# A change to a kernel

A Trainium2 kernel in raw Bass. Each change is traced through the code before it is run; then its result is given, and at the end why.

## The inputs

The reference program's inputs, by name, type and shape:

~~~text
x: float32 [8, 64, 512]
ctx_4096: float32 [8, 1601, 512]
mask_1x1xSxS2_ff0: float32 [1, 1, 64, 1601]
L0_xattn_q_proj_w: float32 [4096, 512]
L0_xattn_k_proj_w: float32 [1024, 512]
L0_xattn_v_proj_w: float32 [1024, 512]
L0_xattn_o_proj_w: float32 [512, 4096]
L0_xattn_q_norm_w: float32 [128]
L0_xattn_k_norm_w: float32 [128]
L0_attn_in_proj_w: float32 [10304, 512]
L0_attn_conv_weight: float32 [6144, 4]
L0_attn_conv_bias: float32 [6144]
L0_attn_dt_bias: float32 [64]
L0_attn_A_log: float32 [64]
L0_attn_D: float32 [64]
L0_attn_norm_weight: float32 [4096]
L0_attn_out_proj_w: float32 [512, 4096]
L0_ffn_route_w: float32 [8, 512]
L0_ffn_A: float32 [8, 16, 512]
L0_ffn_Bw: float32 [8, 512, 16]
~~~

## The kernel

This version passes the check below. Parts that the changes do not touch are left out, as marked.

~~~python
import concourse.bass as bass
from concourse import mybir
from contextlib import ExitStack
F32 = mybir.dt.float32
F16 = mybir.dt.float16
ALU = mybir.AluOpType
ACT = mybir.ActivationFunctionType
AX = mybir.AxisListType
P = 128
BATCH, TOK, HID = 8, 64, 512
KEYS = 1601
KC = HID // P
HEADS, KV_HEADS, HD = 32, 8, 128
REP = HEADS // KV_HEADS
QC = REP * TOK
KT = -(-KEYS // P)
TAIL = KEYS - (KT - 1) * P
KPAD = KT * P
CH = [(0, 400), (400, 400), (800, 400), (1200, KEYS - 1200)]
NCH = len(CH)
PW = 229
PIECES = [(i, min(PW, KEYS - i)) for i in range(0, KEYS, PW)]
NP = len(PIECES)
EPS = 1e-5
NEG = -3.0e38
S_CTX, S_W = 16.0, 64.0
S_Q = 64.0
S_KV = 16.0
S_SQ = 2.0
P_LN = 6.931471805599453
def wait(eng, sem, value):
    if isinstance(value, int) and value <= 0:
        return
    eng.wait_ge(sem, value)
def row(ap, i):
# ... lines 36 to 42 stand in the diff
        def pb(name, shape):
            return ctx.enter_context(nc.psum_tensor(name, shape, F32))
        def sem(name):
            return ctx.enter_context(nc.semaphore(name))
        U = KV_HEADS
        ctx_h, ctx_l = ctx_parts
        ctx_p = sb("ctx_p", [P, KC, PW], F32)
        w_h, w_l = kv_parts
        k_h = sb("k_h", [P, 2, KPAD], F16)
        k_l = sb("k_l", [P, 2, KPAD], F16)
        sq_f = sb("sq_f", [P, KPAD], F32)
        sq_h = sb("sq_h", [P, KPAD], F16)
        sq_l = sb("sq_l", [P, KPAD], F16)
        pick = sb("pick", [P, 4, KT * 4], F16)
        zr = sb("zr", [P, P], F32)
        v_h = sb("v_h", [P, 2, KT, 2 * HD], F16)
        v_l = sb("v_l", [P, 2, KT, 2 * HD], F16)
        S = sb("S", [P, 2, KT, QC], F32)
        p_h = sb("p_h", [P, 2, KT, QC], F16)
        p_l = sb("p_l", [P, 2, KT, QC], F16)
        mask = sb("mask", [P, KT, TOK], F32)
        qh = sb("qh", [P, 4, QC], F16)
        ql = sb("ql", [P, 4, QC], F16)
        o_st = sb("o_st", [P, 4, QC], F32)
        mx = sb("mx", [P, QC], F32)
        top = sb("top", [P, 2], F32)
        ident = sb("ident", [P, P], F32)
        psum_p = sb("psum_p", [P, QC], F32)
        psum_hl = sb("psum_hl", [P, 2, QC], F16)
        ones_h = sb("ones_h", [P, P], F16)
        z = sb("z", [P, 2, 16], F32)
        rk = sb("rk", [P, 2, 16], F32)
        half = sb("half", [P, 16], F32)
        lnb = sb("lnb", [P, 1], F32)
        pF, pQ = out_proj.acc[0:3], out_proj.acc[3]
        pS = [pb(f"pS{i}", [P, 2, QC]) for i in range(2)]
        pO = [pb(f"pO{i}", [P, 2, QC]) for i in range(2)]
        consts = sem("consts")
        mask_in = sem("mask_in")
        ctx_in = sem("ctx_in")
# ... lines 83 to 89 stand in the diff
        ss_ok = sem("ss_ok")
        zr_ok = sem("zr_ok")
        zt_ok = sem("zt_ok")
        z_ok = sem("z_ok")
        rk_ok = sem("rk_ok")
        s_ok = sem("s_ok")
        s_out = sem("s_out")
        mx_ok = sem("mx_ok")
        idt = sem("idt")
        mt_ok = sem("mt_ok")
        top_ok = sem("top_ok")
        mb_ok = sem("mb_ok")
        sub_ok = sem("sub_ok")
        ph_ok = sem("ph_ok")
        pl_ok = sem("pl_ok")
        sum_ok = sem("sum_ok")
        pv_ok = sem("pv_ok")
        part_ok = sem("part_ok")
        den_ok = sem("den_ok")
        o_ok = sem("o_ok")
        o_stored = out_proj.o_stored
        HALF = [(0, 7), (7, KT)]
        VF = -(-KT // 2)
        LEAD = NCH + 3
        FILLS = U * NCH + U // 2 * VF
        def slot(s, i):
            return LEAD + (2 * NCH + VF) * (s // 2) + (NCH + VF - 3) * (s % 2) + i
        def keys_done(b, s):
            return FILLS * b + (slot(s - 1, NCH) if s else NCH)
        def values_done(b, s):
            return FILLS * b + slot(s - s % 2, NCH + VF - 3)
        CTX_USED = slot(U - 2, NCH + 4)
        def loop(eng, body):
            for b in range(NB):
# ... lines 124 to 128 left out
        def is_last(b):
            return isinstance(b, int) and b == NB - 1
# ... lines 131 to 157 left out
        def _(sp):
            sp.wait_ge(consts, 5)
            sp.dma_start(mask[:, 0:KT - 1, :], maskT[0:(KT - 1) * P, :].rearrange("(t p) q -> p t q", p=P)).then_inc(mask_in, 16)
            sp.dma_start(mask[0:TAIL, KT - 1, :], maskT[(KT - 1) * P:KEYS, :]).then_inc(mask_in, 16)
            def load_ctx(b, n):
                c0, w = PIECES[n]
                wait(sp, ctx_lo, NP * (b - 1) + n)
                sp.dma_start(ctx_p[:, :, 0:w], row(ctxT, b)[:, c0:c0 + w].rearrange("(k p) c -> p k c", p=P)).then_inc(ctx_in, 16)
            def load_q(b, s):
                cols = slice(s * QC, (s + 1) * QC)
                sp.dma_start(qh[:, s % 4, :], row(q_hi, b)[:, cols]).then_inc(q_in[s % 4], 16)
                sp.dma_start(ql[:, s % 4, :], row(q_lo, b)[:, cols]).then_inc(q_in[s % 4], 16)
            for stored, groups in zip(q_stored, (HEADS // 8, HEADS // 8 - 1, 1)):
                sp.wait_ge(stored, 32 * groups)
            for s in range(4):
                load_q(0, s)
            def store_pair(b, q):
# ... lines 175 to 177 left out
                dst = o_dram[b] if isinstance(b, int) else o_dram.rearrange("b p n -> (b p) n")[bass.ds(b * P, P)]
                sp.dma_start(dst[:, c], o_st[:, 2 * h:2 * h + 2, :].rearrange("p u q -> p (u q)")).then_inc(o_stored[h], 16)
            def body(b, par):
                last = is_last(b)
                for s in range(U):
                    if s < NP and not last:
                        load_ctx(b + 1, s)
                    if last and s == 4:
                        sp.wait_ge(proj, FILLS * (b - 1) + CTX_USED)
                        sp.wait_ge(o_stored[0], 16 * (2 * b + 1))
                        out_proj.load(sp, 0)
                    if last and s == 6:
                        out_proj.load(sp, 1)
                    if last and s == 7:
                        sp.wait_ge(proj, keys_done(b, s))
                        out_proj.load(sp, 2)
                        out_proj.load(sp, 3)
# ... lines 195 to 202 left out
            store_pair(NB - 1, U // 2 - 1)
        @block.tensor
        def _(pe):
            def split3(out, a, b, first, final):
                for j, (x, y) in enumerate(((a[0], b[0]), (a[0], b[1]), (a[1], b[0]))):
                    mm = pe.matmul(out, x, y, start=first and j == 0, stop=final and j == 2)
                return mm
            def key_fill(n, at, nb, par, head, i):
                wait(pe, fill_lo, n - 2)
                if head == 0 and i == 0:
                    wait(pe, ctx_lo, NP * nb)
                c0, w = CH[i]
                cols = slice(head * HD, (head + 1) * HD)
                for k in range(KC):
                    mm = split3(pF[at % 3][:, 0:w], (w_h[:, 0, k, cols], w_l[:, 0, k, cols]),
                                (ctx_h[par][:, k, c0:c0 + w], ctx_l[par][:, k, c0:c0 + w]), k == 0, k == KC - 1)
                mm.then_inc(proj, 1)
            def value_fill(n, at, par, job, f):
                wait(pe, fill_lo, n - 2)
                pair = job % (U // 2)
                cols = slice(pair * 2 * HD, (pair + 1) * 2 * HD)
                for t in range(2 * f, min(2 * f + 2, KT)):
                    m = min(P, KEYS - t * P)
                    for k in range(KC):
                        mm = split3(pF[at % 3][0:m, (t % 2) * 256:(t % 2) * 256 + 256],
                                    (ctx_h[par][:, k, t * P:t * P + m], ctx_l[par][:, k, t * P:t * P + m]),
                                    (w_h[:, 1, k, cols], w_l[:, 1, k, cols]), k == 0, k == KC - 1)
                mm.then_inc(proj, 1)
            def scores(b, s, p):
# ... lines 232 to 237 left out
                for t in range(2 * p, min(2 * p + 2, KT)):
                    kk = slice(t * P, (t + 1) * P)
                    mm = split3(bank[:, t % 2, :], (k_h[:, s % 2, kk], k_l[:, s % 2, kk]),
                                (qh[:, s % 4, :], ql[:, s % 4, :]), True, True)
                mm.then_inc(s_ok, 1)
            def squares(b, s):
                u = U * b + s
                wait(pe, fill_hi, keys_done(b, s))
                wait(pe, sql_ok, NCH * (u + 1))
                wait(pe, z_ok, u)
                for n, part in enumerate((sq_h, sq_l)):
                    for t in range(KT):
                        c = t % 4
                        mm = pe.matmul(pQ[32 * c:32 * c + 32, 0:P], pick[:, t // 4, 0:32], part[:, t * P:(t + 1) * P],
                                       start=n == 0 and t < 4, stop=n == 1 and t >= KT - 4)
                mm.then_inc(ss_ok, 1)
            def turn_squares(b, s):
                wait(pe, zr_ok, U * b + s + 1)
                pe.transpose(pQ[:, P:2 * P], zr[:, :], ident[:, :]).then_inc(zt_ok, 1)
# ... lines 257 to 259 left out
                wait(pe, o_ok, 2 * (u - 1))
                for h in range(2):
                    mm = pe.transpose(pO[s % 2][:, 1, h * P:(h + 1) * P], mx[:, h * P:(h + 1) * P], ident[:, :])
                mm.then_inc(mt_ok, 1)
            def spread_maxima(b, s):
                wait(pe, top_ok, U * b + s + 1)
                for h in range(2):
                    mm = pe.transpose(pO[s % 2][:, 1, h * P:(h + 1) * P], top[:, h:h + 1].to_broadcast([P, P]), ident[:, :])
                mm.then_inc(mb_ok, 1)
            def values(b, s):
                u = U * b + s
                wait(pe, fill_lo, values_done(b, s))
                wait(pe, o_ok, 2 * (u - 1))
                bank = pO[s % 2]
                hv = slice((s % 2) * HD, (s % 2) * HD + HD)
                for t in range(KT):
                    for h in range(2):
                        if t == HALF[h][0]:
                            wait(pe, ph_ok, 4 * u + 2 * h + 2)
                            wait(pe, pl_ok, 2 * u + h + 1)
                    mm = split3(bank[:, 0, :], (v_h[:, (s // 2) % 2, t, hv], v_l[:, (s // 2) % 2, t, hv]),
                                (p_h[:, s % 2, t, :], p_l[:, s % 2, t, :]), t == 0, t == KT - 1)
                mm.then_inc(pv_ok, 1)
            def denominators(b, s):
# ... lines 284 to 290 stand in the diff
            pe.wait_ge(consts, 5)
            pe.wait_ge(idt, 2)
            squares(0, 0)
            turn_squares(0, 0)
            def body(b, par):
                for s in range(U):
                    ahead = not (is_last(b) and s == U - 1)
                    nb, head = b + (s + 1) // U, (s + 1) % U
                    earlier = before(b, s, 1)
                    def keys(i):
                        if ahead:
                            key_fill(FILLS * b + slot(s, i), slot(s, i), nb, (par + (s + 1) // U) % 2, head, i)
                    def vals(i):
                        if ahead and i < len(value_jobs(s)):
                            job, f = value_jobs(s)[i]
                            value_fill(FILLS * b + slot(s, NCH + i), slot(s, NCH + i), (par + job // (U // 2)) % 2, job, f)
                    def vals_earlier(i):
                        if earlier and i < len(value_jobs((s - 1) % U)):
                            eb, es = earlier
                            job, f = value_jobs(es)[i]
                            value_fill(FILLS * eb + slot(es, NCH + i), slot(es, NCH + i), (par - (1 if s == 0 else 0) + job // (U // 2)) % 2, job, f)
                    scores(b, s, 0)
                    vals_earlier(2)
                    scores(b, s, 1)
# ... lines 315 to 321 left out
                    if not ahead:
                        pe.wait_ge(fill_lo, FILLS * NB)
                        out_proj.multiply(pe, 0, (0, 1))
# ... lines 325 to 327 left out
                    if not ahead:
                        pe.wait_ge(z_ok, U * NB)
                        out_proj.multiply(pe, 0, (2, 3))
# ... lines 331 to 335 left out
                    if not ahead:
                        out_proj.multiply(pe, 1, (0,))
# ... lines 338 to 345 left out
            denominators(NB - 1, U - 2)
            out_proj.multiply(pe, 1, (1, 2, 3))
            values(NB - 1, U - 1)
            denominators(NB - 1, U - 1)
        @block.scalar
        def _(act):
            def ctx_split(b, par, n):
                c0, w = PIECES[n]
                if n == 0:
                    wait(act, proj, FILLS * (b - 2) + CTX_USED)
                wait(act, ctx_in, 16 * (NP * (b - 1) + n + 1))
                act.activation(ctx_h[par][:, :, c0:c0 + w], ctx_p[:, :, 0:w], ACT.Copy, scale=S_CTX).then_inc(ctx_hi, 1)
            def key_fill(n, at, nb, head, i):
                u = U * nb + head
                c0, w = CH[i]
                bank = pF[at % 3]
                wait(act, proj, n + 1)
                if i == 0:
                    wait(act, s_ok, 7 * (u - 1))
                act.activation(k_h[:, head % 2, c0:c0 + w], bank[:, 0:w], ACT.Copy, scale=S_KV / (S_CTX * S_W))
                if i == 0:
                    wait(act, ss_ok, u)
                act.activation(sq_f[:, c0:c0 + w], bank[:, 0:w], ACT.Square, scale=S_SQ / (S_CTX * S_W))
                act.activation(sq_h[:, c0:c0 + w], bank[:, 0:w], ACT.Square, scale=S_SQ / (S_CTX * S_W)).then_inc(fill_hi, 1)
            def value_fill(n, at, b, job, f):
                wait(act, proj, n + 1)
# ... lines 372 to 378 left out
            def gather_squares(b, s):
                wait(act, ss_ok, U * b + s + 1)
                act.activation(zr[:, :], pQ[:, 0:P], ACT.Copy, scale=(S_KV * S_Q / S_SQ) ** 2).then_inc(zr_ok, 1)
# ... lines 382 to 392 left out
            for i in range(NCH):
                key_fill(i, i, 0, 0, i)
            for f in range(3):
                value_fill(NCH + f, NCH + f, 0, 0, f)
            gather_squares(0, 0)
            def body(b, par):
                last = is_last(b)
                for s in range(U):
# ... lines 401 to 406 left out
                    def vals(i):
                        if ahead and i < len(value_jobs(s)):
                            job, f = value_jobs(s)[i]
                            value_fill(FILLS * b + slot(s, NCH + i), slot(s, NCH + i), b, job, f)
                    def vals_earlier(i):
                        if earlier and i < len(value_jobs((s - 1) % U)):
                            eb, es = earlier
                            job, f = value_jobs(es)[i]
                            value_fill(FILLS * eb + slot(es, NCH + i), slot(es, NCH + i), eb, job, f)
# ... lines 416 to 427 left out
                    if last and s in (5, 6):
                        out_proj.high(act, s - 5)
# ... lines 430 to 437 left out
            high(NB - 1, U - 1, 0)
            exponentials(NB - 1, U - 1, 1)
            high(NB - 1, U - 1, 1)
        @block.vector
        def _(dve):
# ... lines 443 to 456 left out
            def ctx_split(b, par, n):
                c0, w = PIECES[n]
                wait(dve, ctx_hi, NP * (b - 1) + n + 1)
                dve.scalar_tensor_tensor(out=ctx_l[par][:, :, c0:c0 + w], in0=ctx_p[:, :, 0:w], scalar=S_CTX,
                                         in1=ctx_h[par][:, :, c0:c0 + w], op0=ALU.mult, op1=ALU.subtract).then_inc(ctx_lo, 1)
            def key_fill(n, at, head, i):
                c0, w = CH[i]
                dve.wait_ge(fill_hi, n + 1)
                dve.scalar_tensor_tensor(out=k_l[:, head % 2, c0:c0 + w], in0=pF[at % 3][:, 0:w], scalar=S_KV / (S_CTX * S_W),
                                         in1=k_h[:, head % 2, c0:c0 + w], op0=ALU.mult, op1=ALU.subtract).then_inc(fill_lo, 1)
# ... lines 467 to 474 left out
            def norms(b, s):
                wait(dve, zt_ok, U * b + s + 1)
                dve.tensor_scalar(z[:, s % 2, :].rearrange("p (j c) -> p c j", c=4), pQ[:, P:2 * P].rearrange("p (c x) -> p c x", c=4)[:, :, 0:4], (S_KV * S_Q) ** 2 * HD * EPS, None, ALU.add).then_inc(z_ok, 1)
# ... lines 478 to 515 left out
            for i in range(NCH):
                key_fill(i, i, 0, i)
            for f in range(3):
                value_fill(NCH + f, NCH + f, 0, f)
            dve.wait_ge(mask_in, 32)
            def body(b, par):
                last = is_last(b)
                for s in range(U):
# ... lines 524 to 528 left out
                    def vals_earlier(i):
                        if earlier and i < len(value_jobs((s - 1) % U)):
                            eb, es = earlier
                            job, f = value_jobs(es)[i]
                            value_fill(FILLS * eb + slot(es, NCH + i), slot(es, NCH + i), job, f)
# ... lines 534 to 557 left out
                    if last and s in (5, 6):
                        out_proj.low(dve, s - 5)
                    subtract(b, s, 0)
            loop(dve, body)
            subtract(NB - 1, U - 1, 1)
            output(NB - 1, U - 2)
            dve.wait_ge(sum_ok, 5 * (U * NB - 1))
            for h in range(2):
                low(dve, NB - 1, U - 1, h)
            total(dve, NB - 1, U - 1)
            output(NB - 1, U - 1)
        @block.gpsimd
        def _(pool):
            def low_squares(n, b, s, i):
                u = U * b + s
                c0, w = CH[i]
# ... lines 574 to 576 left out
                pool.tensor_tensor(sq_l[:, c0:c0 + w], sq_f[:, c0:c0 + w], sq_h[:, c0:c0 + w], ALU.subtract).then_inc(sql_ok, 1)
# ... lines 578 to 584 left out
            for i in range(NCH):
# ... lines 586 to 611 left out
TT = BATCH * TOK // P
ND = BATCH * TOK
# ... lines 614 to 623 left out
def split3(pe, out, a, b, first, final):
    for j, (x, y) in enumerate(((a[0], b[0]), (a[0], b[1]), (a[1], b[0]))):
        mm = pe.matmul(out, x, y, start=first and j == 0, stop=final and j == 2)
    return mm
class LayerNorm:
    def __init__(self, nc, ctx, tag, x, ident, eps, banks, out):
# ... lines 630 to 635 left out
        self.moments, self.std, self.rstd, self.normed, self.turned, self.done = [
            ctx.enter_context(nc.semaphore(f"{tag}_{name}"))
            for name in "moments std rstd normed turned done".split()]
        if len(out) == 2:
            self.high = ctx.enter_context(nc.semaphore(f"{tag}_high"))
# ... lines 641 to 667 left out
    def tile_turned(self, pe, t):
        pe.wait_ge(self.normed, t + 1)
        for k in range(KC):
            mm = pe.transpose(self.banks[t][:, k * P:(k + 1) * P], self.xn[:, t, k * P:(k + 1) * P], self.ident)
        mm.then_inc(self.turned, 1)
    def tile_high(self, act, t):
        act.wait_ge(self.turned, t + 1)
        act.activation(self.out[0][:, :, t * P:(t + 1) * P], self.banks[t][:, :].rearrange("p (k c) -> p k c", k=KC),
                       ACT.Copy, scale=S_H).then_inc(self.high, 1)
    def tile_low(self, dve, t):
# ... lines 678 to 680 left out
        dve.scalar_tensor_tensor(out=tl[:, :, cols], in0=self.banks[t][:, :].rearrange("p (k c) -> p k c", k=KC), scalar=S_H,
                                 in1=th[:, :, cols], op0=ALU.mult, op1=ALU.subtract).then_inc(self.done, 1)
    def vector_turned(self, dve):
        for t in range(TT):
            bank = self.banks[t % len(self.banks)]
            cols = slice(t * P, (t + 1) * P)
            if len(self.out) == 1:
                dve.wait_ge(self.turned, t + 1)
                dve.tensor_copy(self.out[0][:, :, cols], bank[:, :].rearrange("p (k c) -> p k c", k=KC)).then_inc(self.done, 1)
            else:
                th, tl = self.out
                dve.wait_ge(self.high, t + 1)
                dve.scalar_tensor_tensor(out=tl[:, :, cols], in0=bank[:, :].rearrange("p (k c) -> p k c", k=KC), scalar=S_H,
                                         in1=th[:, :, cols], op0=ALU.mult, op1=ALU.subtract).then_inc(self.done, 1)
    def scalar(self, act):
        act.wait_ge(self.moments, 2 * TT)
        act.activation(self.sd[:, :], self.mv[:, :, 1], ACT.Sqrt, bias=self.eps).then_inc(self.std, 1)
    def scalar_turned(self, act):
        if len(self.out) == 2:
            for t in range(TT):
                act.wait_ge(self.turned, t + 1)
                act.activation(self.out[0][:, :, t * P:(t + 1) * P], self.banks[t % len(self.banks)][:, :].rearrange("p (k c) -> p k c", k=KC),
                               ACT.Copy, scale=S_H).then_inc(self.high, 1)
    def tensor(self, pe):
        for t in range(TT):
            pe.wait_ge(self.normed, t + 1)
            wait(pe, self.done, t + 1 - len(self.banks))
            for k in range(KC):
                mm = pe.transpose(self.banks[t % len(self.banks)][:, k * P:(k + 1) * P], self.xn[:, t, k * P:(k + 1) * P], self.ident)
            mm.then_inc(self.turned, 1)
def identity(pool, ident, sem):
    pool.memset(ident, 0.0).then_inc(sem, 1)
# ... lines 713 to 719 stand in the diff
        def sem(name):
            return ctx.enter_context(nc.semaphore(name))
        GR = HEADS // 4
        xs = sb("q_x", [P, TT, HID], F32)
        ident = sb("q_ident", [P, P], F32)
        eps = sb("q_eps", [P, 1], F32)
        eps2 = sb("q_eps2", [P, 1], F32)
        nw = sb("q_nw", [P, 2], F32)
        nwp = sb("q_nwp", [P, 1], F32)
        root = sb("q_root", [P, 1], F32)
        th = sb("q_th", [P, KC, ND], F16)
        tl = sb("q_tl", [P, KC, ND], F16)
        wst = sb("q_wst", [P, 2, KC, 512], F32)
        wh = sb("q_wh", [P, 2, KC, 512], F16)
        wl = sb("q_wl", [P, 2, KC, 512], F16)
        sq = sb("q_sq", [P, 2, 512], F32)
        ss = sb("q_ss", [P, 2, 4], F32)
        sd = sb("q_sd", [P, 2, 4], F32)
        rs = sb("q_rs", [P, 2, 4], F32)
        qs = sb("q_qs", [P, TT, 512], F32)
        kvst = sb("q_kvst", [P, 2, KC, 512], F32)
        kv_h, kv_l = kv_parts
        ctx_f = sb("q_ctx_f", [P, KC, CH[-1][0]], F32)
        def ctx_stage(n):
            c0, w = CH[n]
            return xs[:, :, 0:w] if n == NCH - 1 else ctx_f[:, :, c0:c0 + w]
# ... lines 746 to 753 stand in the diff
        consts = sem("q_consts")
        idt = sem("q_idt")
        w_in = [sem(f"q_w_in{i}") for i in range(2)]
        w_hi = sem("q_w_hi")
        w_lo = sem("q_w_lo")
        q_ok = sem("q_q_ok")
        sq_ok = sem("q_sq_ok")
        sd_ok = sem("q_sd_ok")
        rs_ok = sem("q_rs_ok")
        qs_ok = sem("q_qs_ok")
        t_ok = sem("q_t_ok")
        hi_ok = sem("q_hi_ok")
        lo_ok = sem("q_lo_ok")
        kv_in = [sem(f"q_kv_in{i}") for i in range(2)]
        kv_hi = sem("q_kv_hi")
        kv_lo = sem("q_kv_lo")
        ctx_in = [sem(f"q_ctx_in{n}") for n in range(NCH)]
        ctx_hi = sem("q_ctx_hi")
        ctx_lo = sem("q_ctx_lo")
        ln = LayerNorm(nc, ctx, "qln", xs, ident[:, :], eps[:, 0:1], pT + pR, (th, tl))
        block = ctx.enter_context(nc.Block())
        def loop(eng, body):
            for pair in range(GR // 2):
                for j in range(2):
                    body(pair, j)
        LAG = 2
        def earlier(pair, j, t):
            if t >= LAG:
                return pair, j, t - LAG
            if j:
                return pair, 0, t - LAG + TT
            return None if isinstance(pair, int) and pair == 0 else (pair - 1, 1, t - LAG + TT)
# ... lines 786 to 788 left out
        def store(eng, pair, j, signal):
            g = 2 * pair + j
            wait(eng, lo_ok, TT * (g + 1))
            for dram, st in ((q_hi, qh), (q_lo, ql)):
# ... lines 793 to 795 left out
        def _(sp):
            for t in range(TT):
                sp.dma_start(xs[:, t, :], x[t * P:(t + 1) * P, :]).then_inc(x_in[t], 16)
            sp.dma_start(nw[:, :], norm_w).then_inc(nw_in, 16)
            def body(pair, j):
                g = 2 * pair + j
                wait(sp, w_lo, g - 1)
                src = wqT[:, g * 512:(g + 1) * 512] if isinstance(g, int) else wqT[:, bass.ds(g * 512, 512)]
                sp.dma_start(wst[:, j, :, :], src.rearrange("(k p) c -> p k c", p=P)).then_inc(w_in[j], 16)
            def load_kv(n):
                sp.dma_start(kvst[:, n % 2, :, :], kvT[n // 2][:, 512 * (n % 2):512 * (n % 2) + 512]
# ... lines 807 to 811 left out
            def load_ctx(n):
                c0, w = CH[n]
                sp.dma_start(ctx_stage(n), ctxT[0][:, c0:c0 + w].rearrange("(k p) c -> p k c", p=P)).then_inc(ctx_in[n], 16)
            for n in range(NCH - 1):
# ... lines 816 to 818 left out
            load_ctx(NCH - 1)
            for g in range(3, GR):
                body(g // 2, g % 2)
                if g in (3, 4):
                    sp.wait_ge(kv_lo, g - 2)
                    load_kv(g - 1)
            store(sp, GR // 2 - 1, 1, stored[2])
        @block.gpsimd
        def _(pool):
            identity(pool, ident[:, :], idt)
            def body(pair, j):
                if not (isinstance(pair, int) and pair == GR // 2 - 1 and j == 1):
                    store(pool, pair, j, stored[j])
            loop(pool, body)
        @block.tensor
        def _(pe):
            pe.wait_ge(idt, 2)
            ln.tensor(pe)
            def turn(pair, j, t):
                n = TT * (2 * pair + j) + t
                wait(pe, qs_ok, n + 1)
                wait(pe, lo_ok, n - 1)
                for h in range(4):
                    mm = pe.transpose(pR[t % 2][:, :].rearrange("p (b h q) -> p h b q", b=2, h=4)[:, h, :, :],
                                      qs[:, t, h * P:(h + 1) * P], ident[:, :])
                mm.then_inc(t_ok, 1)
            def body(pair, j):
                g = 2 * pair + j
                wait(pe, w_lo, g + 1)
                for t in range(TT):
                    n = TT * g + t
                    wait(pe, qs_ok, n - TT + 1)
                    if g == 0:
                        pe.wait_ge(ln.done, t + 1)
                    for k in range(KC):
                        mm = split3(pe, pQ[t][:, :], (th[:, k, t * P:(t + 1) * P], tl[:, k, t * P:(t + 1) * P]),
                                    (wh[:, j, k, :], wl[:, j, k, :]), k == 0, k == KC - 1)
                    mm.then_inc(q_ok, 1)
# ... lines 857 to 864 stand in the diff
                n = TT * (2 * pair + j) + t
                if t == 0:
                    wait(act, stored[j], 32 * pair)
                wait(act, t_ok, n + 1)
                if isinstance(pair, int) and pair == 0 and j == 0 and t == 0:
                    act.wait_ge(consts, 3)
                act.activation(qh[:, j, 2 * t:2 * t + 2, :].rearrange("p b c -> p (b c)"), pR[t % 2][:, :], ACT.Copy,
                               scale=nwp[:, 0:1]).then_inc(hi_ok, 1)
            def split(pair, j):
                g = 2 * pair + j
                wait(act, w_in[j], 16 * (pair + 1))
                wait(act, q_ok, TT * (g - 1))
                act.activation(wh[:, j, :, :], wst[:, j, :, :], ACT.Copy, scale=S_W).then_inc(w_hi, 1)
            def gap_split(kind, n):
                if kind == "W":
                    act.wait_ge(kv_in[n % 2], 16 * (n // 2 + 1))
                    act.activation(kv_h[:, n // 2, :, 512 * (n % 2):512 * (n % 2) + 512], kvst[:, n % 2, :, :],
                                   ACT.Copy, scale=S_W).then_inc(kv_hi, 1)
                else:
                    c0, w = CH[n]
                    act.wait_ge(ctx_in[n], 16)
                    act.activation(ctx_h[:, :, c0:c0 + w], ctx_stage(n), ACT.Copy, scale=S_CTX).then_inc(ctx_hi, 1)
            act.wait_ge(consts, 2)
# ... lines 888 to 891 left out
            def body(pair, j):
                g = 2 * pair + j
                for t in range(TT):
                    if t == 2 and not (isinstance(g, int) and g == GR - 1):
# ... lines 896 to 899 left out
                    for h in range(4):
                        i = act.activation(sq[:, t % 2, h * HD:(h + 1) * HD], pQ[t][:, h * HD:(h + 1) * HD], ACT.Square,
# ... lines 902 to 904 left out
                    act.activation(sd[:, t % 2, :], ss[:, t % 2, :], ACT.Sqrt, bias=eps2[:, 0:1],
                                   scale=(S_H * S_W / S_Q) ** 2 / HD).then_inc(sd_ok, 1)
# ... lines 907 to 911 left out
            for t in range(TT - LAG, TT):
                high(GR // 2 - 1, 1, t)
        @block.vector
        def _(dve):
# ... lines 916 to 924 left out
            def gap_split(kind, n):
                if kind == "W":
                    cols = slice(512 * (n % 2), 512 * (n % 2) + 512)
                    dve.wait_ge(kv_hi, n + 1)
                    dve.scalar_tensor_tensor(out=kv_l[:, n // 2, :, cols], in0=kvst[:, n % 2, :, :], scalar=S_W,
                                             in1=kv_h[:, n // 2, :, cols], op0=ALU.mult, op1=ALU.subtract).then_inc(kv_lo, 1)
                else:
                    c0, w = CH[n]
                    dve.wait_ge(ctx_hi, n + 1)
                    dve.scalar_tensor_tensor(out=ctx_l[:, :, c0:c0 + w], in0=ctx_stage(n), scalar=S_CTX,
                                             in1=ctx_h[:, :, c0:c0 + w], op0=ALU.mult, op1=ALU.subtract).then_inc(ctx_lo, 1)
# ... lines 936 to 944 left out
            def body(pair, j):
                g = 2 * pair + j
                for t in range(TT):
                    n = TT * g + t
                    if t == 2 and not (isinstance(g, int) and g == GR - 1):
# ... lines 950 to 954 left out
                    dve.tensor_tensor(qs[:, t, :].rearrange("p (h c) -> p h c", h=4),
                                      pQ[t][:, :].rearrange("p (h c) -> p h c", h=4),
                                      rs[:, t % 2, :].unsqueeze(2).to_broadcast([P, 4, HD]), ALU.mult).then_inc(qs_ok, 1)
# ... lines 958 to 962 left out
            for t in range(TT - LAG, TT):
                low(GR // 2 - 1, 1, t)
class OutputProjection:
    HS = 2
    GR = HEADS // HS
    GW = HS * TOK
    SLOTS = 4
    def __init__(self, nc, ctx, woT, o_dram, ctx_parts, kv_parts):
        self.woT, self.o_dram = woT, o_dram
        self.acc = [ctx.enter_context(nc.psum_tensor(f"p_acc{t}", [P, 512], F32)) for t in range(TT)]
        self.o_stored = [ctx.enter_context(nc.semaphore(f"o_stored{h}")) for h in range(2)]
        self.g_in = [ctx.enter_context(nc.semaphore(f"p_g_in{i}")) for i in range(self.SLOTS)]
        self.hi, self.lo, self.made = [ctx.enter_context(nc.semaphore("p_" + n)) for n in ("hi", "lo", "made")]
        HS, GW = self.HS, self.GW
        stage, parts = BATCH * GW * 2, HS * ND
        free_h, free_l = [part[0][:, :, :].rearrange("p k c -> p (k c)") for part in ctx_parts]
        keys_h, keys_l = [part[:, 0, :, :].rearrange("p k c -> p (k c)") for part in kv_parts]
        def staged(a):
            o, w = a[:, 0:stage].bitcast(F32), a[:, stage:2 * stage].bitcast(F32)
            return o.rearrange("p (b c) -> p b c", b=BATCH), w.rearrange("p (h c) -> p h c", h=HS)
# ... lines 983 to 988 left out
    def more(self, nc, ctx):
        HS, GW = self.HS, self.GW
        self.st.append((ctx.enter_context(nc.sbuf_tensor("p_ost", [P, BATCH, GW], F32))[:, :, :],
                        ctx.enter_context(nc.sbuf_tensor("p_wst", [P, HS, HID], F32))[:, :, :]))
# ... lines 993 to 997 left out
    def load(self, sp, g):
        i, turn = self.slot(g)
        before = g - 1 if g < 2 else g - self.SLOTS
        wait(sp, self.lo, 2 * (before + 1))
        ost, wst = self.st[i]
        sp.dma_start(ost, self.o_dram[:, :, g * self.GW:(g + 1) * self.GW].rearrange("b p c -> p b c")).then_inc(self.g_in[i], 16)
        sp.dma_start(wst, self.woT[g * self.HS * P:(g + 1) * self.HS * P, :].rearrange("(h p) c -> p h c", p=P)).then_inc(self.g_in[i], 16)
    def high(self, act, g):
        i, turn = self.slot(g)
        ost, wst = self.st[i]
        oh, ol, wh, wl = self.parts[g % self.SLOTS]
        act.wait_ge(self.g_in[i], 32 * (turn + 1))
        wait(act, self.made, g + 1 - self.SLOTS)
        act.activation(oh.rearrange("p h (b q) -> p h b q", b=BATCH), ost.rearrange("p b (h q) -> p h b q", h=self.HS),
                       ACT.Copy, scale=S_O).then_inc(self.hi, 1)
        act.activation(wh, wst, ACT.Copy, scale=S_W).then_inc(self.hi, 1)
    def low(self, dve, g):
# ... lines 1015 to 1017 left out
        for h in range(self.HS):
            i = dve.scalar_tensor_tensor(out=ol[:, h, :].rearrange("p (b q) -> p b q", b=BATCH),
                                         in0=ost.rearrange("p b (h q) -> p h b q", h=self.HS)[:, h, :, :], scalar=S_O,
                                         in1=oh[:, h, :].rearrange("p (b q) -> p b q", b=BATCH), op0=ALU.mult, op1=ALU.subtract)
# ... lines 1022 to 1024 left out
    def multiply(self, pe, g, tiles):
        oh, ol, wh, wl = self.parts[g % self.SLOTS]
        pe.wait_ge(self.lo, 2 * (g + 1))
        for t in tiles:
            cols = slice(t * P, (t + 1) * P)
            for h in range(self.HS):
                mm = split3(pe, self.acc[t][:, :], (oh[:, h, cols], ol[:, h, cols]), (wh[:, h, :], wl[:, h, :]),
                            g == 0 and h == 0, g == self.GR - 1 and h == self.HS - 1)
        if g == self.GR - 1 or g < self.GR - 2 and tiles[-1] == TT - 1:
            mm.then_inc(self.made, 1)
def output_projection(nc, start, proj, x, x1):
    with ExitStack() as ctx:
        proj.more(nc, ctx)
        xs = ctx.enter_context(nc.sbuf_tensor("p_x", [P, TT, HID], F32))
        x_in = ctx.enter_context(nc.semaphore("p_x_in"))
        added = ctx.enter_context(nc.semaphore("p_added"))
        GR = proj.GR
        banks = [ctx.enter_context(nc.psum_tensor(f"p_ln{t}", [P, 512], F32)) for t in range(TT)]
# ... lines 1043 to 1046 left out
        def _(sp):
            for g in range(4, GR):
                if g == 3 * GR // 4:
                    for h in range(2):
                        sp.wait_ge(proj.o_stored[h], 16 * BATCH * KV_HEADS // 4)
                proj.load(sp, g)
# ... lines 1053 to 1055 left out
        def _(act):
            for g in range(2, GR):
                proj.high(act, g)
# ... lines 1059 to 1065 left out
        def _(dve):
            for g in range(2, GR):
                proj.low(dve, g)
            start.vector(dve)
            dve.wait_ge(x_in, 16)
            def add(t):
                dve.wait_ge(proj.made, GR - 2 + t + 1)
                dve.scalar_tensor_tensor(out=x1[:, t, :], in0=proj.acc[t][:, :], scalar=1.0 / (S_O * S_W), in1=xs[:, t, :],
# ... lines 1074 to 1086 left out
        def _(pe):
            for g in range(2, GR - 2):
                proj.multiply(pe, g, range(TT))
            pe.wait_ge(start.idt, 2)
            for t in range(TT):
                for g in (GR - 2, GR - 1):
                    proj.multiply(pe, g, (t,))
# ... lines 1094 to 1096 left out
class SsmStart:
    def __init__(self, nc, ctx, winG, wdtT, heads_par):
        def sb(name, shape, dt=F32):
            return ctx.enter_context(nc.sbuf_tensor("s_" + name, shape, dt))
# ... lines 1101 to 1103 left out
        self.after = sb("after", [P, P])
        self.eps = sb("eps", [P, 1])
        self.hp = sb("hp", [P, 2, SSM_HEADS])
        self.th, self.tl = [sb(n, [P, KC, ND], F16) for n in ("th", "tl")]
        self.wst, self.wh, self.wl = [sb(n, [P, KC, NIN * P], dt) for n, dt in (("wst", F32), ("wh", F16), ("wl", F16))]
        self.wdt, self.wdh, self.wdl = [sb(n, [P, KC, SSM_HEADS], dt) for n, dt in (("wdt", F32), ("wdh", F16), ("wdl", F16))]
        (self.idt, self.cst, self.wdt_in, self.hp_in, self.wdt_hi, self.wdt_lo, self.wA_in, self.wA_hi, self.wA_lo,
         self.wB_in, self.wB_hi, self.wB_lo) = [ctx.enter_context(nc.semaphore("s_" + n)) for n in (
# ... lines 1112 to 1120 left out
        ident, upto, after, idt = self.ident, self.upto, self.after, self.idt
# ... lines 1122 to 1151 left out
def state_space_and_experts(nc, start, winG, woutG, params, x1, raT, bwT, out):
    with ExitStack() as ctx:
        def sb(name, shape, dt=F32):
            return ctx.enter_context(nc.sbuf_tensor(name, shape, dt))
        def sem(name):
            return ctx.enter_context(nc.semaphore("m_" + name))
        G = GROUPS
        ident, ones, upto, after, eps, hp = start.ident, start.ones, start.upto, start.after, start.eps, start.hp
# ... lines 1160 to 1174 left out
        xq = sb("m_xq", [P, 2, BATCH, 2, TOK])
# ... lines 1176 to 1195 left out
        hT = sb("f_hT", [P, KC, ND])
        ra = sb("f_ra", [P, KC, NL])
# ... lines 1198 to 1205 left out
        bank = [ctx.enter_context(nc.psum_tensor(f"m_b{i}", [P, 512], F32)) for i in range(4)]
        pI, pO = bank[0:3], bank[3]
        HB = 256
        ab = ctx.enter_context(nc.psum_tensor("m_ab", [P, 2, 512], F32))
        cd = ctx.enter_context(nc.psum_tensor("m_cd", [P, 2, 512], F32))
        pD, pX, pY, pCB = ab[:, :, 0:HB], ab[:, :, HB:], cd[:, :, 0:HB], cd[:, 0, HB:HB + P]
        pS = cd[:, 1, HB:HB + TT]
        pT = ab[:, 0, :]
        (dtp, sp_dve, sp_act, dt_ok, wC_in, wC_hi, wC_lo, ip, gat, cv0, cvs, conv, silu, dq_ok, xt, dx, cb, cm, r_ok, d_ok,
         e_ok, m_ok, y_ok, yev, sqy, sqa, sqs, ssm, msn, rsy, yg, yhi, ylo, op, acc) = [sem(n) for n in (
             "dtp sp_dve sp_act dt_ok wC_in wC_hi wC_lo ip gat cv0 cvs conv silu dq_ok xt dx cb cm r_ok d_ok "
             "e_ok m_ok y_ok yev sqy sqa sqs ssm msn rsy yg yhi ylo op acc").split()]
        (x_in, x_const, x_mom, x_std, x_rstd, x_xn, x_turn, x_hT, x_lg, x_chain, x_w, x_wt, x_wT, x_out, x_add, x_stored) = [
            sem("x_" + n) for n in "in const mom std rstd xn turn hT lg chain w wt wT out add stored".split()]
# ... lines 1220 to 1262 left out
        def _(pool):
# ... lines 1264 to 1276 left out
            def tile_power(g, t):
                wait(pool, msn, g + t + 1)
                wait(pool, acc, TT * (g + 1))
# ... lines 1280 to 1283 left out
            def power(g):
                wait(pool, msn, g + 1)
                wait(pool, acc, TT * (g + 1))
# ... lines 1287 to 1334 left out
        def _(pe):
            pe.wait_ge(wdt_lo, 1)
            for t in range(TT):
                for k in range(KC):
                    mm = split3(pe, ab[:, 0, t * SSM_HEADS:(t + 1) * SSM_HEADS], (th[:, k, t * P:(t + 1) * P], tl[:, k, t * P:(t + 1) * P]),
                                (wdh[:, k, :], wdl[:, k, :]), k == 0, k == KC - 1)
            mm.then_inc(dtp, 1)
            def input_chunk(g, n):
# ... lines 1343 to 1352 left out
                for k in range(KC):
                    mm = split3(pe, pI[n % 3][:, :], (wh[:, k, c:c + P], wl[:, k, c:c + P]),
                                (th[:, k, :], tl[:, k, :]), k == 0, k == KC - 1)
                mm.then_inc(ip, 1)
            def out_tile(g, par, t, bank=pO):
# ... lines 1358 to 1360 left out
                if bank is pO:
                    wait(pe, acc, TT * (g + 1) + t)
                else:
                    wait(pe, conv, CONV * (g + 1))
                for j in range(GCH):
                    mm = split3(pe, bank[:, :], (yh[:, t, j, :], yl[:, t, j, :]), (woh[:, par, j, :], wol[:, par, j, :]), j == 0, j == GCH - 1)
# ... lines 1367 to 1423 left out
            def turn_normed(t):
# ... lines 1425 to 1429 left out
                for k in range(KC):
                    mm = pe.transpose(pT[:, k * P:(k + 1) * P], fxn[:, t, k * P:(k + 1) * P], ident[:, :])
                mm.then_inc(x_turn, 1)
            def logits(t):
# ... lines 1434 to 1439 left out
                for k in range(KC):
                    mm = pe.matmul(lg_bank[t % 2][:, 0:NL], hT[:, k, t * P:(t + 1) * P], ra[:, k, :], start=k == 0, stop=k == KC - 1)
# ... lines 1442 to 1445 left out
            def expert_out(t):
                wait(pe, x_wT, t + 1)
                pe.wait_ge(acc, TT * G + t + 1)
# ... lines 1449 to 1551 left out
        def _(act):
# ... lines 1553 to 1595 left out
            def finish_conv(g, j):
# ... lines 1597 to 1599 left out
                if j < GCH:
                    act.activation(xq[:, j % 2, :, j // 2, :], cv[:, j % 2, :].rearrange("p (b q) -> p b q", b=BATCH), ACT.Silu).then_inc(silu, 1)
# ... lines 1602 to 1624 left out
            def normed_turned(t):
                wait(act, x_turn, t + 1)
                act.activation(hT[:, :, t * P:(t + 1) * P], pT.rearrange("p (k c) -> p k c", k=KC), ACT.Copy).then_inc(x_hT, 1)
# ... lines 1628 to 1731 left out
        def _(dve):
# ... lines 1733 to 1739 left out
            dve.sem_inc(acc, TT)
# ... lines 1741 to 1789 left out
            def taps(g, j):
                n = CONV * g + j
                wait(dve, cv0, n + 1)
                acc_v = cv[:, j % 2, :].rearrange("p (b q) -> p b q", b=BATCH)
                src = pI[(GCH + j) % 3][:, :].rearrange("p (b q) -> p b q", b=BATCH)
# ... lines 1795 to 1846 left out
            def accumulate(g, t):
# ... lines 1848 to 1850 left out
                wait(dve, acc, TT * g + t + 1)
                dve.scalar_tensor_tensor(out=x1[:, t, :], in0=(out_bank[t] if final else pO)[:, :], scalar=rs[:, t:t + 1], in1=x1[:, t, :],
                                         op0=ALU.mult, op1=ALU.add).then_inc(acc, 1)
            def moments(t):
                dve.wait_ge(acc, TT * G + t + 1)
# ... lines 1856 to 1980 left out
                normed(1)
                accumulate(g, 2)
                moments(2)
                route(0)
                accumulate(g, 3)
                normed(2)
                moments(3)
                route(1)
                normed(3)
                add_experts(0)
                route(2)
                add_experts(1)
                route(3)
                add_experts(2)
                add_experts(3)
            loop(dve, body, last)
def perceiver_block(nc, x, ctxT, maskT, wqT, wkT, wvT, woT, norm_w, winG, wdtT, woutG, params, heads_par, raT, bwT, out):
    q_hi = nc.dram_tensor("q_hi_scratch", [BATCH, P, HEADS * TOK], F16, kind="Internal").ap()
    q_lo = nc.dram_tensor("q_lo_scratch", [BATCH, P, HEADS * TOK], F16, kind="Internal").ap()
    o_dram = nc.dram_tensor("o_scratch", [BATCH, P, HEADS * TOK], F32, kind="Internal").ap()
    with ExitStack() as late:
        with ExitStack() as early:
            ctx_parts = [[early.enter_context(nc.sbuf_tensor(f"{n}{i}", [P, KC, KEYS + 3], F16, side="right")) for i in range(2)]
# ... lines 2004 to 2012 stand in the diff
        state_space_and_experts(nc, start, winG, woutG, params, x1, raT, bwT, out)
def kernel(**inputs):
    import numpy as np
    import concourse.bacc as bacc
    from concourse.bass_utils import run_bass_kernel_spmd
    a = {n: np.asarray(v) for n, v in inputs.items()}
    win = a["L0_attn_in_proj_w"].T
    conv_dim = INNER + 2 * GROUPS * P
    def group_columns(g):
        gw = GCH * P
        return [win[:, INNER + g * gw:INNER + (g + 1) * gw],
                win[:, 2 * INNER + g * P:2 * INNER + (g + 1) * P],
                win[:, 2 * INNER + GROUPS * P + g * P:2 * INNER + GROUPS * P + (g + 1) * P],
                win[:, g * gw:(g + 1) * gw]]
    def conv_rows(v, g):
        gw = GCH * P
        rows = np.concatenate([v[g * gw:(g + 1) * gw], v[INNER + g * P:INNER + (g + 1) * P],
                               v[INNER + GROUPS * P + g * P:INNER + GROUPS * P + (g + 1) * P]])
        return rows.reshape((CONV, P) + v.shape[1:]).swapaxes(0, 1)
    def channels(v, g):
        return v[g * GCH * P:(g + 1) * GCH * P].reshape(GCH, P).T
    d_rows = np.repeat(a["L0_attn_D"], SSM_P)
    params = np.stack([np.concatenate([conv_rows(a["L0_attn_conv_weight"], g).reshape(P, CONV * TAPS),
                                       conv_rows(a["L0_attn_conv_bias"], g), channels(d_rows, g),
                                       channels(a["L0_attn_norm_weight"], g)], axis=1) for g in range(GROUPS)])
    data = {
        "x": a["x"].reshape(ND, HID),
        "ctxT": a["ctx_4096"].transpose(0, 2, 1),
        "maskT": a["mask_1x1xSxS2_ff0"].reshape(TOK, KEYS).T,
        "wqT": a["L0_xattn_q_proj_w"].T,
        "wkT": a["L0_xattn_k_proj_w"].T,
        "wvT": a["L0_xattn_v_proj_w"].T,
        "woT": a["L0_xattn_o_proj_w"].T,
        "norm_w": np.stack([a["L0_xattn_q_norm_w"], a["L0_xattn_k_norm_w"]], axis=1),
# ... lines 2047 to 2062 left out
    return r.results[0]["out_dram"].reshape(BATCH, TOK, HID)
~~~

## The check

Each version is built for the chip and then run in the instruction-level simulator with its race detector on. The run must end, and the outputs must be finite and agree with the reference within bounds. A version can fail by a data race, a semaphore race, a deadlock, NaN or inf, wrong values, a read of memory that it has not written, or a refusal by the build. The simulator fills memory that was never written with NaN and refuses most reads of bytes that still belong to an earlier tile.

## Change 1, to the kernel above

~~~diff
--- before.py
+++ after.py
@@ -36,7 +36,8 @@
     if isinstance(i, int):
         return ap[i]
     return ap[bass.ds(i, 1)].rearrange("o p n -> (o p) n")
-def cross_attention(nc, ctxT, maskT, kv_parts, ctx_parts, q_hi, q_lo, q_stored, o_dram, out_proj, NB=BATCH):
+AHEAD = 3
+def cross_attention(nc, ctxT, maskT, kv_parts, ctx_parts, q_hi, q_lo, q_stored, o_dram, out_proj, proj, NB=BATCH):
     with ExitStack() as ctx:
         def sb(name, shape, dt):
             return ctx.enter_context(nc.sbuf_tensor(name, shape, dt))
@@ -83,7 +84,6 @@
         ctx_hi = sem("ctx_hi")
         ctx_lo = sem("ctx_lo")
         q_in = [sem(f"q_in{r}") for r in range(4)]
-        proj = sem("proj")
         fill_hi = sem("fill_hi")
         fill_lo = sem("fill_lo")
         sql_ok = sem("sql_ok")
@@ -284,7 +284,7 @@
                 wait(pe, part_ok, 2 * (U * b + s + 1))
                 pe.matmul(pO[s % 2][:, 1, :], ones_h[:, :], psum_hl[:, 0, :], start=True, stop=False)
                 pe.matmul(pO[s % 2][:, 1, :], ones_h[:, :], psum_hl[:, 1, :], start=False, stop=True).then_inc(den_ok, 1)
-            for i in range(NCH):
+            for i in range(AHEAD, NCH):
                 key_fill(i, i, 0, 0, 0, i)
             for f in range(3):
                 value_fill(NCH + f, NCH + f, 0, 0, f)
@@ -713,7 +713,7 @@
     pool.wait_ge(sem, 1)
     pool.affine_select(out=ident, in_=ident, compare_op=ALU.not_equal, fill=1.0, base=0,
                        pattern=[[-1, P]], channel_multiplier=1).then_inc(sem, 1)
-def queries(nc, x, wqT, norm_w, q_hi, q_lo, kvT, ctxT, kv_parts, ctx_parts, stored):
+def queries(nc, x, wqT, norm_w, q_hi, q_lo, kvT, ctxT, kv_parts, ctx_parts, stored, fills, proj):
     with ExitStack() as ctx:
         def sb(name, shape, dt):
             return ctx.enter_context(nc.sbuf_tensor(name, shape, dt))
@@ -746,8 +746,8 @@
         ctx_h, ctx_l = [part[0] for part in ctx_parts]
         qh = sb("q_qh", [P, 2, BATCH, 4 * TOK], F16)
         ql = sb("q_ql", [P, 2, BATCH, 4 * TOK], F16)
-        pT = [ctx.enter_context(nc.psum_tensor(f"q_pT{i}", [P, 512], F32)) for i in range(2)]
-        pQ = [ctx.enter_context(nc.psum_tensor(f"q_pQ{i}", [P, 512], F32)) for i in range(TT)]
+        pT = fills[0:2]
+        pQ = fills[2:4] + [ctx.enter_context(nc.psum_tensor(f"q_pQ{i}", [P, 512], F32)) for i in range(2, TT)]
         pR = [ctx.enter_context(nc.psum_tensor(f"q_pR{i}", [P, 512], F32)) for i in range(2)]
         x_in = [sem(f"q_x_in{t}") for t in range(TT)]
         nw_in = sem("q_nw_in")
@@ -857,8 +857,21 @@
                     if earlier(pair, j, t):
                         turn(*earlier(pair, j, t))
             loop(pe, body)
-            for t in range(TT - LAG, TT):
-                turn(GR // 2 - 1, 1, t)
+            def first_keys(i):
+                c0, w = CH[i]
+                wait(pe, kv_lo, 1)
+                wait(pe, ctx_lo, i + 1)
+                if i == 2:
+                    wait(pe, qs_ok, TT * (GR - 1) + 1)
+                for k in range(KC):
+                    mm = split3(pe, fills[i][:, 0:w], (kv_h[:, 0, k, 0:HD], kv_l[:, 0, k, 0:HD]),
+                                (ctx_h[:, k, c0:c0 + w], ctx_l[:, k, c0:c0 + w]), k == 0, k == KC - 1)
+                mm.then_inc(proj, 1)
+            first_keys(0)
+            turn(GR // 2 - 1, 1, TT - 2)
+            first_keys(1)
+            turn(GR // 2 - 1, 1, TT - 1)
+            first_keys(2)
         @block.scalar
         def _(act):
             def high(pair, j, t):
@@ -2004,9 +2017,10 @@
                          for n in ("ctx_h", "ctx_l")]
             kv_parts = [early.enter_context(nc.sbuf_tensor(n, [P, 2, KC, KV_HEADS * HD], F16, side="right")) for n in ("w_h", "w_l")]
             q_stored = [early.enter_context(nc.semaphore(f"q_stored{i}")) for i in range(3)]
-            queries(nc, x, wqT, norm_w, q_hi, q_lo, (wkT, wvT), ctxT, kv_parts, ctx_parts, q_stored)
+            proj_ok = early.enter_context(nc.semaphore("proj"))
             proj = OutputProjection(nc, early, woT, o_dram, ctx_parts, kv_parts)
-            cross_attention(nc, ctxT, maskT, kv_parts, ctx_parts, q_hi, q_lo, q_stored, o_dram, proj)
+            queries(nc, x, wqT, norm_w, q_hi, q_lo, (wkT, wvT), ctxT, kv_parts, ctx_parts, q_stored, proj.acc, proj_ok)
+            cross_attention(nc, ctxT, maskT, kv_parts, ctx_parts, q_hi, q_lo, q_stored, o_dram, proj, proj_ok)
             x1 = late.enter_context(nc.sbuf_tensor("x1", [P, TT, HID], F32))
             start = SsmStart(nc, late, winG, wdtT, heads_par)
             output_projection(nc, start, proj, x, x1)
~~~

### Trace

1. The diff, hunk by hunk.
 - Hunk 1 adds `AHEAD = 3` and gives `cross_attention` a parameter `proj`.
 - Hunk 2 removes its local `proj = sem("proj")`.
 - Hunk 3 makes the PE prologue start at `for i in range(AHEAD, NCH)`, so only key fill 3 stays there.
 - Hunk 4 gives `queries` the parameters `fills` and `proj`.
 - Hunk 5 puts `pT` on `fills[0:2]` and the first two `pQ` on `fills[2:4]`.
 - Hunk 6 replaces the last two `turn` calls on PE by three `first_keys` calls mixed with them.
 - Hunk 7 creates `proj_ok`, builds `OutputProjection` before `queries`, and passes `proj.acc` and `proj_ok`.

2. Names and arguments. The call ends `q_stored, proj.acc, proj_ok`, against `stored, fills, proj`. The other ends `o_dram, proj, proj_ok`, against `o_dram, out_proj, proj`. The positions agree. Inside `first_keys`, `split3(pe, ...)` is the module-level function that takes `pe`. `kv_h, kv_l` and `ctx_h, ctx_l` are set near the top of `queries`, and `kv_lo`, `ctx_lo`, `qs_ok` are its semaphores. `AHEAD` is read in `cross_attention` only, as a global. Every name resolves.

3. PSUM space. TT = 512 // 128 = 4. During `queries`, `acc` takes 4 banks, `q_pQ2` and `q_pQ3` take 2, and `pR` takes 2: 8 of 8. In `cross_attention`, `acc` takes 4, `pS` takes 2 of [P,2,256] fp32 (2 KiB each), and `pO` takes 2: again 8. The printed constructor of `OutputProjection` allocates no SBUF tensor; lines 983 to 988 are left out, but its extra staging buffers come in `more`. Its 9 semaphores plus `proj` join roughly 40 in `queries`, below the 256 on the core, of which some are reserved. The earlier construction therefore fits.

4. Legality of the new matmul. The stationary operand is `kv_h[:, 0, k, 0:HD]`, 128 by 128 F16 in SBUF. The moving operand is `ctx_h[:, k, c0:c0 + w]` with w = 400 for i = 0, 1, 2. The output is `fills[i][:, 0:w]`, 128 partitions by 400 fp32, inside one bank. These are the operands of the removed `key_fill` for head 0, batch 0, because `ctx_h` here is `part[0]` and par was 0. The first of twelve matmuls has `start`, the last has `stop`.

5. Is `acc[0]` or `acc[1]` still in use when `first_keys(0)` or `first_keys(1)` writes it? LayerNorm's banks are `pT + pR`, so LN tiles 0 and 1 sit in `acc[0]` and `acc[1]`. Readers are the ScalarE copy in `scalar_turned` and the VectorE low part, which waits on `high`. VectorE then increments `done`. In PE's body at g = 0, `pe.wait_ge(ln.done, t + 1)` reaches 4 at t = 3. All LN reads have completed before any g = 1 matmul, let alone the tail. No other printed line uses `pT`, and the bank is free.

6. Is `acc[2]`, which is now `pQ[0]`, free for `first_keys(2)`? Its last writer is g = 7, t = 0, so n = 28, with PE itself writing. The reads are the ScalarE squares and the VectorE product that increments `qs_ok`. The new wait is `qs_ok >= 4 * 7 + 1 = 29`, reached by the product of n = 28. That product needs `rs`, made from `sd`, which comes from the squares' sums; the exact waits of that chain stand in lines left out. It is the same count that the body uses to overwrite a `pQ` bank: at the n that is TT later, `n - TT + 1` = 29. The wait guards the right tile. `acc[3]` is not written by `first_keys`.

7. Are the operands written by then? `kv_lo >= 1` comes from `gap_split("W", 0)`, whose VectorE part waits `kv_hi >= 1`. Chunk n = 0 covers columns 0 to 511 of part 0, which includes columns 0 to 127 for all four k. For contexts, `ctx_lo >= i + 1` with chunks split in ascending order: the VectorE part of chunk n waits `ctx_hi >= n + 1`. Count 1, 2, 3 covers chunks 0, 1, 2 = [0,400), [400,800), [800,1200). Each `first_keys(i)` reads exactly chunk i. The high parts are complete too, since VectorE reads them before it writes the low ones.

8. Could the new waits close a cycle? PE now waits at `first_keys(0)` before `turn(3, 1, 2)` for t = 2. A cycle needs a context split placed behind something that needs this turn. On ScalarE the consumers of turns 2 and 3 of the last group are the closing `high` loop, the last statements there; on VectorE they are the closing `low` loop, again last. All gap splits stand before them in each stream. Inside the body of g = 7, t = 2 and 3 use `earlier` = turns 0 and 1, which PE issued in its own body. SP issues `load_ctx(0..2)` before its g >= 3 loop, and its final `store` comes after all loads. Some lines around 816 and 896 are left out, but a gap split itself waits only on its DMA and on its ScalarE half. No cycle shows.

9. Turn order. `turn(.., 2)` waits `qs_ok >= 31` and `lo_ok >= 29`; `turn(.., 3)` waits 32 and 30. Both are met by earlier lows of t = 0 and 1. `first_keys(1)` between them waits on `ctx_lo >= 2` only, and `first_keys(2)` comes after both turns, so the lows are never held by it.

10. The counter `proj`. Three increments occur in `queries`, giving 3. In `cross_attention`, PE adds fill 3 (value 4), then value fills 4, 5, 6 (values 5 to 7). ScalarE's `wait(act, proj, n + 1)` for n = 0, 1, 2 passes with 1, 2, 3, in PE's order of fills 0, 1, 2, and later thresholds such as `FILLS * (b - 2) + CTX_USED` keep the same totals. All increments are from PE, whose matmuls complete in program order, so no other increment can meet a wait early. The semaphore belongs to `early`, as do `q_stored`, which likewise carries counts from one block into the next.

11. Bank reuse in `cross_attention`. Fill 3 goes to `pF[0]` and waits `fill_lo >= 1`, after VectorE drained fill 0. ScalarE's three reads of fill 0 precede `fill_hi`, which VectorE awaits. Fill 4 goes to bank 1 with `fill_lo >= 2`, fill 5 to bank 2 with 3, fill 6 to bank 0 with 4. The removed trips had waits of n - 2 <= 0, and `ctx_lo` at NP * 0, all skipped; nothing useful was lost. ScalarE and VectorE still loop over all four fills, and the data in banks 0 to 2 sits in `proj.acc`, alive through `early`. Between first_keys and fill 3 no other printed access touches those banks.

12. `acc[3]` in the next function. The last `queries` reads of `pQ[1]` precede its closing `low` calls; `squares(0, 0)` writes it only after `fill_hi >= 4` and `sql_ok >= 4`, on ScalarE and GpSimd work issued in the second block. ScalarE's squares there are behind its own earlier stream, and VectorE's `qs` reads precede the lows that end its first stream. The physical banks were likewise reused from one block to the next before.

13. Weighing. The riskiest new access is `first_keys(2)` writing `acc[2]` while tile 28's products may be read; `wait(pe, qs_ok, TT * (GR - 1) + 1)` closes it. Banks 0 and 1 are closed by `ln.done`, operands by `kv_lo` and `ctx_lo`, counts by step 10. What remains open is only the unseen gap schedule. The forecast is that the version will pass.

Verdict before the run: it passes the check (chance of passing: 90 in 100).

### Result

The version passed the check. It also gave the right result on a Trainium2 chip.

## Why change 1 passed

A near version read memory that it had not written, or went out of bounds:

~~~text
RuntimeError: Attempt to read data for psum tensor p_acc0 (id: 9) accessed memory that's potentially conflicting with
  - q_pT0 (line 749, 
~~~

From that version to this one:

~~~diff
--- before.py
+++ after.py
@@ -714,5 +714,5 @@
     pool.affine_select(out=ident, in_=ident, compare_op=ALU.not_equal, fill=1.0, base=0,
                        pattern=[[-1, P]], channel_multiplier=1).then_inc(sem, 1)
-def queries(nc, x, wqT, norm_w, q_hi, q_lo, kvT, ctxT, kv_parts, ctx_parts, stored, proj):
+def queries(nc, x, wqT, norm_w, q_hi, q_lo, kvT, ctxT, kv_parts, ctx_parts, stored, fills, proj):
     with ExitStack() as ctx:
         def sb(name, shape, dt):
@@ -747,6 +747,6 @@
         qh = sb("q_qh", [P, 2, BATCH, 4 * TOK], F16)
         ql = sb("q_ql", [P, 2, BATCH, 4 * TOK], F16)
-        pT = [ctx.enter_context(nc.psum_tensor(f"q_pT{i}", [P, 512], F32)) for i in range(2)]
-        pQ = [ctx.enter_context(nc.psum_tensor(f"q_pQ{i}", [P, 512], F32)) for i in range(TT)]
+        pT = fills[0:2]
+        pQ = fills[2:4] + [ctx.enter_context(nc.psum_tensor(f"q_pQ{i}", [P, 512], F32)) for i in range(2, TT)]
         pR = [ctx.enter_context(nc.psum_tensor(f"q_pR{i}", [P, 512], F32)) for i in range(2)]
         x_in = [sem(f"q_x_in{t}") for t in range(TT)]
@@ -865,5 +865,5 @@
                     wait(pe, qs_ok, TT * (GR - 1) + 1)
                 for k in range(KC):
-                    mm = split3(pe, (pT[0], pT[1], pQ[0])[i][:, 0:w], (kv_h[:, 0, k, 0:HD], kv_l[:, 0, k, 0:HD]),
+                    mm = split3(pe, fills[i][:, 0:w], (kv_h[:, 0, k, 0:HD], kv_l[:, 0, k, 0:HD]),
                                 (ctx_h[:, k, c0:c0 + w], ctx_l[:, k, c0:c0 + w]), k == 0, k == KC - 1)
                 mm.then_inc(proj, 1)
@@ -2019,6 +2019,6 @@
             q_stored = [early.enter_context(nc.semaphore(f"q_stored{i}")) for i in range(3)]
             proj_ok = early.enter_context(nc.semaphore("proj"))
-            queries(nc, x, wqT, norm_w, q_hi, q_lo, (wkT, wvT), ctxT, kv_parts, ctx_parts, q_stored, proj_ok)
             proj = OutputProjection(nc, early, woT, o_dram, ctx_parts, kv_parts)
+            queries(nc, x, wqT, norm_w, q_hi, q_lo, (wkT, wvT), ctxT, kv_parts, ctx_parts, q_stored, proj.acc, proj_ok)
             cross_attention(nc, ctxT, maskT, kv_parts, ctx_parts, q_hi, q_lo, q_stored, o_dram, proj, proj_ok)
             x1 = late.enter_context(nc.sbuf_tensor("x1", [P, TT, HID], F32))
~~~

The easiest place to break was the identity of the banks that carry fills 0 to 2 from `queries` into `cross_attention`. PE writes them in `first_keys`. ScalarE and VectorE read them later as `pF[at % 3]`, which is `out_proj.acc[0:3]`. Under this check, data may here only cross if writer and reader use the same tensors. Building `OutputProjection(nc, early, ...)` before `queries` and setting `pT = fills[0:2]` and `pQ = fills[2:4] + ...` ensures that: `acc` is entered in `early`, which outlives both functions.

The near version wrote `(pT[0], pT[1], pQ[0])[i]`, tensors owned by the ExitStack inside `queries`, and built `OutputProjection` only afterwards. Its message refuses a read of `p_acc0` as conflicting with `q_pT0`: the bytes were still counted as the other tensor's. The rule comes from the message and the stated check, not from a skill page.

Within the banks the waits also hold: `ln.done` reaches 4 at g = 0, and `wait(pe, qs_ok, TT * (GR - 1) + 1)` is 29, tile n = 28 of `acc[2]`. Operands follow `kv_lo >= 1` and `ctx_lo >= i + 1`. In `cross_attention` fill 3 overwrites `pF[0]` only after `fill_lo >= 1`.

The trace in hindsight. The forecast was right. Step 11 decided it, with "the data in banks 0 to 2 sits in `proj.acc`, alive through `early`", backed by step 6's count of 29 and step 5's `ln.done`. One phrase in step 11 is false: "Between first_keys and fill 3 no other printed access touches those banks". ScalarE and VectorE `key_fill` for fill 0 read `pF[0]` there, and fill 3's `fill_lo >= 1` waits for them. Step 8 rested partly on the left-out gap schedule and on an SP loop body not printed; the passing run settles that no deadlock arises in the simulator. Step 12's reuse across blocks leaned partly on the earlier code. Step 9's "waits on `ctx_lo >= 2` only" is not exact: every `first_keys` call also waits `kv_lo >= 1`, which `first_keys(0)` has already passed, so the conclusion stands.

To carry over. When work is moved earlier so that a PSUM result crosses from one function to the next, check that writer and reader name the same tensor and that its context stays open across both, besides counting the semaphore waits.
